# A change to a kernel

A Trainium2 kernel in Tile for eight cores. Each change is traced through the code before it is run; then its result is given, and at the end why.

## The reference

~~~python
import numpy as np
import jax
import jax.numpy as jnp
def _softmax(x, axis=-1):
    return jax.nn.softmax(x, axis=axis)
def _gelu(x):
    return jax.nn.gelu(x, approximate=True)
def _silu(x):
    return jax.nn.silu(x)
def _sigmoid(x):
    return jax.nn.sigmoid(x)
def _layernorm(x, axis=-1, eps=1e-05):
    m = jnp.mean(x, axis=axis, keepdims=True)
    v = jnp.var(x, axis=axis, keepdims=True)
    return (x - m) / jnp.sqrt(v + eps)
def _scatter_add(tgt, idx, src, axis=0):
    return tgt.at[idx].add(src)
def _segment_sum(src, seg, n):
    return jax.ops.segment_sum(src, seg, n)
kernel_name = 'mk_sandwich_d1_jaxref_r8_5c4851'
def setup_float32(seed: int=0):
    np.random.seed(seed)
    _w = jnp.asarray
    def _L0_attn_setup():
        import jax, jax.numpy as jnp
        import numpy as np
        B, L, IN_DIM = (4, 256, 128)
        H, D = (16, 64)
        OUT_DIM = 128
        key = jax.random.key(0)
        k1, k2, k3 = jax.random.split(key, 3)
        inputs = jax.random.normal(k1, (B, L, IN_DIM), dtype=jnp.float32)
        W_qkv = jax.random.normal(k2, (IN_DIM, 3 * H * D), dtype=jnp.float32) * IN_DIM ** (-0.5)
        W_out = jax.random.normal(k3, (H * D, OUT_DIM), dtype=jnp.float32) * (H * D) ** (-0.5)
        return {'inputs': inputs, 'W_qkv': W_qkv, 'W_out': W_out}
    _L0_attn_in = _L0_attn_setup()
    def _L0_ffn_setup():
        import jax, jax.numpy as jnp
        import numpy as np
        D_MODEL = 128
        D_FF = 512
        N_EXPERTS = 8
        INIT_SCALE = 0.1
        def _trunc_normal(key, shape, std):
            return std * jax.random.truncated_normal(key, -2.0, 2.0, shape, dtype=jnp.float32)
        key = jax.random.key(0)
        ks = jax.random.split(key, 5)
        x = jax.random.normal(ks[0], (4, 128, D_MODEL), dtype=jnp.float32)
        router_W = _trunc_normal(ks[1], (D_MODEL, N_EXPERTS), INIT_SCALE / np.sqrt(D_MODEL))
        router_b = jnp.zeros((N_EXPERTS,), dtype=jnp.float32)
        W1 = _trunc_normal(ks[2], (N_EXPERTS, D_MODEL, D_FF), INIT_SCALE / np.sqrt(D_MODEL))
        b1 = jnp.zeros((N_EXPERTS, D_FF), dtype=jnp.float32)
        W2 = _trunc_normal(ks[3], (N_EXPERTS, D_FF, D_MODEL), INIT_SCALE / np.sqrt(D_FF))
        b2 = jnp.zeros((N_EXPERTS, D_MODEL), dtype=jnp.float32)
        return {'x': x, 'router_W': router_W, 'router_b': router_b, 'W1': W1, 'b1': b1, 'W2': W2, 'b2': b2}
    _L0_ffn_in = _L0_ffn_setup()
    _d = {'L0_attn_inputs': _L0_attn_in['inputs'], 'L0_attn_W_qkv': _L0_attn_in['W_qkv'], 'L0_attn_W_out': _L0_attn_in['W_out'], 'L0_ffn_router_W': _L0_ffn_in['router_W'], 'L0_ffn_router_b': _L0_ffn_in['router_b'], 'L0_ffn_W1': _L0_ffn_in['W1'], 'L0_ffn_b1': _L0_ffn_in['b1'], 'L0_ffn_W2': _L0_ffn_in['W2'], 'L0_ffn_b2': _L0_ffn_in['b2']}
    _x0 = _d['L0_attn_inputs']
    _d['L0_attn_inputs'] = jax.random.normal(jax.random.fold_in(jax.random.key(0), 1), (2, 1024, 128), dtype=_x0.dtype)
    del _x0
    return _d
def reference_float32(L0_attn_inputs, L0_attn_W_qkv, L0_attn_W_out, L0_ffn_router_W, L0_ffn_router_b, L0_ffn_W1, L0_ffn_b1, L0_ffn_W2, L0_ffn_b2):
    def _L0_attn_ref(inputs, W_qkv, W_out):
        import jax, jax.numpy as jnp
        import numpy as np
        B, L, IN_DIM = (4, 256, 128)
        H, D = (16, 64)
        OUT_DIM = 128
        b, l, _ = inputs.shape
        qkv = inputs @ W_qkv
        q, k, v = jnp.split(qkv, 3, axis=-1)
        q = q.reshape(b, l, H, D)
        k = k.reshape(b, l, H, D)
        v = v.reshape(b, l, H, D)
        score = jnp.einsum('bihd,bjhd->bijh', q, k) / D ** 0.5
        mask = jnp.tril(jnp.ones((l, l), dtype=score.dtype))[None, :, :, None]
        masked_score = score * mask + 1e+30 * (mask - 1.0)
        wmat = jax.nn.softmax(masked_score, axis=2)
        out = jnp.einsum('bijh,bjhd->bihd', wmat, v).reshape(b, l, H * D)
        return out @ W_out
    def _L0_ffn_ref(x, router_W, router_b, W1, b1, W2, b2):
        import jax, jax.numpy as jnp
        import numpy as np
        D_MODEL = 128
        D_FF = 512
        N_EXPERTS = 8
        INIT_SCALE = 0.1
        def _trunc_normal(key, shape, std):
            return std * jax.random.truncated_normal(key, -2.0, 2.0, shape, dtype=jnp.float32)
        logits = jnp.einsum('bsd,de->bse', x.astype(jnp.float32), router_W) + router_b
        probs = jax.nn.softmax(logits, axis=-1)
        top1 = jnp.argmax(probs, axis=-1)
        mask = jax.nn.one_hot(top1, N_EXPERTS, dtype=x.dtype)
        gates = mask * probs.astype(x.dtype)
        h = jax.nn.relu(jnp.einsum('bsd,edf->besf', x, W1) + b1[:, None, :])
        y = jnp.einsum('besf,efd->besd', h, W2) + b2[:, None, :]
        out = jnp.einsum('bse,besd->bsd', gates, y)
        return out
    x = L0_attn_inputs
    x = x + _layernorm(_L0_attn_ref(_layernorm(x, axis=-1), L0_attn_W_qkv, L0_attn_W_out), axis=-1)
    x = x + _layernorm(_L0_ffn_ref(_layernorm(x, axis=-1), L0_ffn_router_W, L0_ffn_router_b, L0_ffn_W1, L0_ffn_b1, L0_ffn_W2, L0_ffn_b2), axis=-1)
    return x
_drawn_inputs = setup_float32
def setup_float32(seed=0):
    import zlib
    import numpy as np
    out = dict(_drawn_inputs(seed))
    spreads = {'L0_ffn_router_b': (0.0, 0.1), 'L0_ffn_b1': (0.0, 0.1), 'L0_ffn_b2': (0.0, 0.1)}
    factors = {}
    for name, (base, spread) in spreads.items():
        noise = np.random.default_rng([zlib.crc32(name.encode()), seed]).standard_normal(out[name].shape)
        drawn = base * np.exp(spread * noise) if base else spread * noise
        out[name] = jnp.asarray(drawn.astype(out[name].dtype))
    for name, factor in factors.items():
        out[name] = (out[name] * factor).astype(out[name].dtype)
    return out
def setup_inputs():
    return {k: jnp.asarray(v).astype(jnp.bfloat16) for k, v in setup_float32(0).items()}
def reference(**inputs):
    out = reference_float32(**{k: v.astype(jnp.float32) for k, v in inputs.items()})
    return jax.tree.map(lambda v: v.astype(jnp.bfloat16), out)
~~~

## The kernel

This version passes the check below.

~~~python
from contextlib import ExitStack
from concourse import mybir
import concourse.bass as bass
from concourse.masks import make_identity
F32 = mybir.dt.float32
F16 = mybir.dt.float16
BF = mybir.dt.bfloat16
U32 = mybir.dt.uint32
AF = mybir.ActivationFunctionType
ALU = mybir.AluOpType
GROUPS = [list(range(8))]
BANK = 2048
def input_shard_spec():
    return {"L0_attn_inputs": (None, ("core_a", "core_b", "hbm"), None)}
def kernel(tc, ins, outs):
    nc = tc.nc
    x = ins["L0_attn_inputs"]
    wqkv = ins["L0_attn_W_qkv"]
    wout = ins["L0_attn_W_out"]
    rw = ins["L0_ffn_router_W"]
    rb = ins["L0_ffn_router_b"]
    w1 = ins["L0_ffn_W1"]
    b1 = ins["L0_ffn_b1"]
    w2 = ins["L0_ffn_W2"]
    b2 = ins["L0_ffn_b2"]
    out = outs[0]
    with ExitStack() as es:
        cst = es.enter_context(tc.sbuf_pool(name="cst", bufs=1))
        wk = es.enter_context(tc.sbuf_pool(name="wk", bufs=2))
        pP = es.enter_context(tc.sbuf_pool(name="pP", bufs=7))
        ps = es.enter_context(tc.psum_pool(name="ps", bufs=1))
        turn = {"S": 0, "M": 0, "z": 0}
        places = {"S": (0, 2), "M": (6, 7), "z": (0, 1, 2), "O": (4,)}
        def psum(kind, shape, dtype, name):
            n = turn.get(kind, 0)
            turn[kind] = n + 1
            spots = places[kind]
            return ps.tile(shape, dtype, name=f"{name}_{n}", offset=BANK * spots[n % len(spots)])
        xs = cst.tile([128, 2, 128], BF, name="xs")
        nc.sync.dma_start(out=xs[:], in_=x[:, :, :].rearrange("b p d -> p b d"))
        nc.scalar.preload_act_table_set("natural_log_exp_and_others")
        wq = cst.tile([128, 3, 128], BF, name="wq")
        pid = nc.sync.partition_id()
        nc.sync.dma_start(
            out=wq[:],
            in_=wqkv[:, :].rearrange("d (t c) -> d t c", t=3)[:, :, bass.ds(pid * 128, 128)],
        )
        eps = cst.tile([128, 1], F32, name="eps")
        nc.vector.memset(eps[:], 1e-5)
        ident = cst.tile([128, 128], F16, name="ident")
        make_identity(nc, ident[:])
        identf = cst.tile([128, 128], F32, name="identf")
        make_identity(nc, identf[:])
        V = cst.tile([128, 16, 2, 65], F16, name="V")
        nc.gpsimd.memset(V[:, :, :, 64:65], 1.0)
        iota8 = cst.tile([128, 8], F32, name="iota8")
        nc.gpsimd.iota(iota8[:], pattern=[[1, 8]], base=0, channel_multiplier=0, allow_small_or_imprecise_dtypes=True)
        def rstd_of(var, tag):
            r = wk.tile([128, 1], F32, name="r" + tag)
            lnv = wk.tile([128, 1], F32, name="lnv" + tag)
            nc.scalar.activation(lnv[:], var, AF.Ln, bias=eps[:])
            nc.scalar.activation(r[:], lnv[:], AF.Exp, scale=-0.5)
            return r
        def stats(src, tag, pool=None):
            st = wk.tile([128, 6], F32, name="st" + tag)
            mv = (pool or wk).tile([128, 2], F32, name="mv" + tag)
            nc.vector.bn_stats(st[:], src)
            nc.vector.bn_aggr(mv[:], st[:])
            return mv
        XT = [cst.tile([128, 8, 128], F16, name=f"XT{b}") for b in range(2)]
        OT = [cst.tile([128, 8, 128], F16, name=f"OT{b}") for b in range(2)]
        ORx = [cst.tile([128, 8, 128], F16, name=f"OR{b}") for b in range(2)]
        OUTB = [cst.tile([128, 128], BF, name=f"OUTB{b}") for b in range(2)]
        OUTG = [cst.tile([64, 8, 2, 128], BF, name=f"OUTG{b}") for b in range(2)]
        mesh = es.enter_context(ExitStack())
        cc = mesh.enter_context(tc.collective(
            replica_groups=GROUPS,
            shared_outs=[t[:] for t in XT + ORx + OUTG], sems=6))
        def send(k, dst, src, **pat):
            cc = link[0]
            inc = cc.remote_dma_broadcast_einops(dst[:], src[:], remote_sem=cc.sems[k], **pat)
            cc.wait_inc(cc.sems[k], inc, acquire=[dst[:]])
        link = [cc]
        mvx = []
        for b in range(2):
            mv = stats(xs[:, b, :], f"x{b}", cst)
            mvx.append(mv)
            r = rstd_of(mv[:, 1:2], "x")
            xn = wk.tile([128, 128], F16, name="xn")
            nc.vector.tensor_scalar(xn[:], xs[:, b, :], mv[:, 0:1], r[:], ALU.subtract, ALU.mult)
            pt = psum("M", [128, 128], F16, "pt")
            nc.tensor.transpose(pt[:], xn[:], ident[:])
            xnT = cst.tile([128, 128], F16, name=f"xnT{b}")
            nc.vector.tensor_copy(xnT[:], pt[:])
            send(b, XT[b], xnT, repeat="R p c -> S p R c")
        xf32 = []
        xc32 = []
        for b in range(2):
            t = cst.tile([128, 128], F32, name=f"xf32_{b}")
            nc.gpsimd.tensor_copy(t[:], xs[:, b, :])
            xf32.append(t)
            t = cst.tile([128, 128], F32, name=f"xc32_{b}")
            nc.gpsimd.tensor_scalar(t[:], xs[:, b, :], mvx[b][:, 0:1], None, ALU.subtract)
            xc32.append(t)
        wo = cst.tile([128, 8, 128], BF, name="wo")
        w1s = cst.tile([128, 8, 128, 4], BF, name="w1s")
        w2s = cst.tile([128, 8, 4, 128], BF, name="w2s")
        b1r = cst.tile([128, 128, 4], BF, name="b1r")
        b2r = cst.tile([128, 128], BF, name="b2r")
        sel = cst.tile([128, 8, 128], BF, name="sel")
        nc.gpsimd.memset(b1r[:], 0.0)
        nc.gpsimd.memset(b2r[:], 0.0)
        nc.gpsimd.memset(sel[:], 1.0)
        nc.gpsimd.affine_select(out=sel[:], in_=sel[:], pattern=[[-1, 8], [0, 128]], compare_op=ALU.is_equal, fill=0.0, base=0, channel_multiplier=1)
        b1c = cst.tile([128, 4, 8], F32, name="b1c")
        identb = cst.tile([8, 8], BF, name="identb")
        rwb = cst.tile([128, 8], BF, name="rwb")
        rwf = cst.tile([128, 8], F32, name="rwf")
        rbb = cst.tile([128, 8], BF, name="rbb")
        def load_weights():
            gate = cst.tile([1, 1], F16, name="gate")
            g = nc.sync.dma_start(out=gate[:], in_=XT[1][0:1, 0, 0:1])
            loads = [
                (wo[:], wout[:, :].rearrange("(r p) n -> p r n", p=128)),
                (rwb[:], rw[:, :]),
                (rbb[:], rb[:].unsqueeze(0).to_broadcast([128, 8])),
                (b1r[0:8, :, :], b1[:, :].rearrange("e (p c) -> e p c", c=4)),
                (b2r[0:8, :], b2[:, :]),
            ]
            for e in range(0, 8, 4):
                loads.append((w1s[:, e:e + 4, :, :], w1[e:e + 4, :, :].rearrange("e d (p c) -> d e p c", c=4)))
            for e in range(0, 8, 4):
                loads.append((w2s[:, e:e + 4, :, :], w2[e:e + 4, :, :].rearrange("e (p c) n -> p e c n", c=4)))
            with tc.issue_after(g.ins):
                for dst, src in loads:
                    nc.sync.dma_start(out=dst, in_=src)
            nc.vector.tensor_copy(rwf[:], rwb[:])
            nc.vector.tensor_copy(identb[:], ident[0:8, 0:8])
        def prep_b1():
            pb = psum("M", [128, 4, 8], BF, "pb")
            for c in range(4):
                nc.tensor.transpose(pb[:, c, :], b1r[0:8, :, c], identb[:])
            nc.vector.tensor_copy(b1c[:], pb[:])
        KT = [[cst.tile([128, 512], F16, name=f"KT{b}{c}") for c in range(2)] for b in range(2)]
        QT = [[cst.tile([128, 512], F16, name=f"QT{b}{c}") for c in range(2)] for b in range(2)]
        RC = cst.tile([128, 4, 2, 4], F32, name="RC")
        def proj(b, c, t):
            xc = XT[b][:, 4 * c:4 * c + 4, :].rearrange("p r c -> p (r c)")
            pm = psum("M", [128, 512], F32, "pm")
            nc.tensor.matmul(pm[:], lhsT=wq[:, t, :], rhs=xc, start=True, stop=True)
            nc.vector.tensor_copy((QT, KT)[t][b][c][:], pm[:])
        def proj_first():
            xc = XT[0][:, 0:4, :].rearrange("p r c -> p (r c)")
            parts = []
            for bank, t, lo, hi, eng in ((0, 0, 0, 256, 0), (1, 0, 256, 512, 1), (2, 1, 0, 128, 0), (3, 1, 128, 512, 1)):
                pm = ps.tile([128, 512], F32, name=f"pf{bank}", offset=BANK * bank)
                nc.tensor.matmul(pm[:, 0:hi - lo], lhsT=wq[:, t, :], rhs=xc[:, lo:hi], start=True, stop=True)
                dst = (QT, KT)[t][0][0][:, lo:hi]
                if eng:
                    nc.scalar.copy(dst, pm[:, 0:hi - lo])
                else:
                    nc.vector.tensor_copy(dst, pm[:, 0:hi - lo])
        def projv(b, c):
            pm = psum("M", [128, 4, 128], F32, "pm")
            for t in range(4):
                nc.tensor.matmul(pm[:, t, :], lhsT=XT[b][:, 4 * c + t, :], rhs=wq[:, 2, :], start=True, stop=True)
            blk = 8 * b + 4 * c
            nc.vector.tensor_copy(V[:, blk:blk + 4, :, 0:64], pm[:].rearrange("p t (h e) -> p t h e", h=2))
        steps = []
        for b in range(2):
            for c in range(2):
                js = list(range(4 * c + 4))
                packs = [[(j, 128 * max(0, j - 4 * c))] for j in js[:-2]] + [[(js[-2], 0), (js[-1], 256)]]
                if (b, c) == (1, 1):
                    packs = [packs[i] for i in (0, 4, 5, 6, 1, 2, 3)]
                for i, pk in enumerate(packs):
                    steps.append((b, c, pk, i == 0, i == len(packs) - 1))
        Pt = {}
        otile = {}
        def scores(k):
            b, c, pk, first, last = steps[k]
            s = psum("S", [128, 2, 512], F32, "s")
            for j, col in pk:
                n = 512 - 128 * max(0, j - 4 * c)
                for h in range(2):
                    nc.tensor.matmul(
                        s[:, h, col:col + n],
                        lhsT=KT[b][j // 4][64 * h:64 * h + 64, 128 * (j % 4):128 * (j % 4) + 128],
                        rhs=QT[b][c][64 * h:64 * h + 64, 512 - n:512],
                        start=True, stop=True)
            lo = pk[0][1]
            hi = pk[-1][1] + 512 - 128 * max(0, pk[-1][0] - 4 * c)
            P = pP.tile([128, 2, 512], F16, name="P", tag="P")
            nc.scalar.activation(P[:, :, lo:hi], s[:, :, lo:hi], AF.Exp, scale=0.125)
            for j, col in pk:
                if j >= 4 * c:
                    dg = P[:, :, col:col + 128]
                    nc.gpsimd.affine_select(out=dg, in_=dg, pattern=[[0, 2], [1, 128]], compare_op=ALU.is_ge, fill=0.0, base=0, channel_multiplier=-1)
            Pt[k] = P
        def values(k):
            b, c, pk, first, last = steps[k]
            if first:
                otile[b, c] = psum("O", [128, 2, 512], F32, "o")
            o = otile[b, c]
            P = Pt.pop(k)
            for j, col in pk:
                q0 = max(0, j - 4 * c)
                order = list(range(q0 + 1, 4)) + [q0] if j >= 4 * c else list(range(4))
                for h in range(2):
                    for i, qb in enumerate(order):
                        nc.tensor.matmul(
                            o[:, h, 65 * qb:65 * qb + 65],
                            lhsT=P[:, h, col + 128 * (qb - q0):col + 128 * (qb - q0) + 128],
                            rhs=V[:, 8 * b + j, h, :],
                            start=(j == 0 and i == 0), stop=(last and j == pk[-1][0]), skip_group_check=True)
        onorm = {}
        def normalise(b, c):
            o = otile[b, c]
            oo = o[:, :, 0:260].rearrange("p h (q e) -> p h q e", e=65)
            rc = RC[:, 2 * b + c, :, :]
            nc.vector.reciprocal(rc, oo[:, :, :, 64])
            on = wk.tile([128, 4, 2, 64], F16, name="on")
            for q in range(0, 4, 2):
                nc.vector.tensor_tensor(
                    on[:, q:q + 2, :, :].rearrange("p q h e -> p h q e"), oo[:, :, q:q + 2, 0:64],
                    rc[:, :, q:q + 2].unsqueeze(3).to_broadcast([128, 2, 2, 64]), ALU.mult)
            onorm[b, c] = on
        def flip(b, c):
            on = onorm.pop((b, c))
            pt = psum("M", [128, 4, 128], F16, "ptO")
            for q in range(4):
                nc.tensor.transpose(pt[:, q, :], on[:, q, :, :].rearrange("p h e -> p (h e)"), ident[:])
            nc.vector.tensor_copy(OT[b][:, 4 * c:4 * c + 4, :], pt[:])
        def exchange(b):
            send(2 + b, ORx[b], OT[b], rearrange="R p S c -> S p R c")
        F = {}
        def small(name):
            return wk.tile([128, 1], F32, name=name)
        def front1(b):
            a = psum("M", [128, 128], F32, "a")
            for r in range(8):
                nc.tensor.matmul(a[:], lhsT=ORx[b][:, r, :], rhs=wo[:, r, :], start=(r == 0), stop=(r == 7))
            mva = stats(a[:], "a")
            junk = wk.tile([128, 128], F32, name="junk")
            cov = small("cov")
            nc.vector.scalar_tensor_tensor(junk[:], a[:], 1.0 / 64, xc32[b][:], ALU.mult, ALU.mult, accum_out=cov[:])
            F[b] = dict(a=a, mva=mva, cov=cov, acc=None, h={}, y={})
        def front2(b):
            F[b]["ra"] = rstd_of(F[b]["mva"][:, 1:2], "a")
        def front3(b):
            f = F[b]
            tv = small("tv")
            nc.vector.tensor_scalar(tv[:], f["mva"][:, 1:2], f["ra"][:], f["cov"][:], ALU.mult, ALU.add)
            vu = small("vu")
            nc.vector.tensor_scalar(vu[:], tv[:], f["ra"][:], mvx[b][:, 1:2], ALU.mult, ALU.add)
            f["vu"] = vu
        def front4(b):
            F[b]["ru"] = rstd_of(F[b]["vu"][:], "u")
        def front5(b):
            f = F[b]
            u = wk.tile([128, 128], F32, name="u")
            nc.vector.scalar_tensor_tensor(u[:], f["a"][:], f["ra"][:], xf32[b][:], ALU.mult, ALU.add)
            mr = small("mr")
            nc.vector.tensor_tensor(mr[:], f["mva"][:, 0:1], f["ra"][:], ALU.mult)
            mu = small("mu")
            nc.vector.tensor_tensor(mu[:], mr[:], mvx[b][:, 0:1], ALU.add)
            x2 = wk.tile([128, 128], F32, name="x2")
            nc.gpsimd.tensor_scalar(x2[:], u[:], mr[:], None, ALU.subtract)
            f.update(u=u, mu=mu, x2=x2)
        def front6(b):
            f = F[b]
            xf = wk.tile([128, 128], F32, name="xf")
            nc.vector.tensor_scalar(xf[:], f["u"][:], f["mu"][:], f["ru"][:], ALU.subtract, ALU.mult)
            f["xf"] = xf
        def front7(b):
            f = F[b]
            pt = psum("M", [128, 128], F32, "ptx")
            nc.tensor.transpose(pt[:], f["xf"][:], identf[:])
            xT16 = wk.tile([128, 128], BF, name="xT16")
            nc.vector.tensor_copy(xT16[:], pt[:])
            xT32 = wk.tile([128, 128], F32, name="xT32")
            nc.vector.tensor_copy(xT32[:], pt[:])
            f.update(xT16=xT16, xT32=xT32)
        def router1(b):
            f = F[b]
            pl = psum("M", [128, 8], F32, "pl")
            nc.tensor.matmul(pl[:], lhsT=f["xT32"][:], rhs=rwf[:], start=True, stop=True)
            lg = wk.tile([128, 8], F32, name="lg")
            nc.vector.tensor_tensor(lg[:], pl[:], rbb[:], ALU.add)
            mx = wk.tile([128, 8], F32, name="mx")
            nc.vector.max(out=mx[:], in_=lg[:])
            nmx = small("nmx")
            nc.vector.tensor_scalar(nmx[:], mx[:, 0:1], -1.0, None, ALU.mult)
            ix = wk.tile([128, 8], U32, name="ix")
            nc.vector.max_index(ix[:], mx[:], lg[:])
            f.update(lg=lg, nmx=nmx, ix=ix)
        def router2(b):
            f = F[b]
            ex = wk.tile([128, 8], F32, name="ex")
            sm = small("sm")
            nc.scalar.activation(ex[:], f["lg"][:], AF.Exp, bias=f["nmx"][:], accum_out=sm[:])
            f["sm"] = sm
        def router3(b):
            f = F[b]
            ixf = small("ixf")
            nc.vector.tensor_copy(ixf[:], f["ix"][:, 0:1])
            g = small("g")
            nc.vector.reciprocal(g[:], f["sm"][:])
            gt = wk.tile([128, 8], F32, name="gt")
            nc.vector.tensor_scalar(gt[:], iota8[:], ixf[:], g[:], ALU.is_equal, ALU.mult)
            f["gt"] = gt
        ON_DVE = (1, 3)
        BY_CHUNK = (2, 4, 6)
        def up_bias(b, e):
            f = F[b]
            z = psum("z", [128, 4, 128], F32, "z")
            if e not in BY_CHUNK:
                for c in range(4):
                    nc.tensor.matmul(z[:, c, :], lhsT=b1r[:, :, c], rhs=sel[:, e, :], start=(c == 0), stop=False, skip_group_check=True)
            f["h"][e] = z
        def up(b, e):
            f = F[b]
            if e not in f["h"]:
                up_bias(b, e)
            z = f["h"][e]
            for c in range(4):
                nc.tensor.matmul(z[:, c, :], lhsT=w1s[:, e, :, c], rhs=f["xT16"][:], start=(e in BY_CHUNK and c == 0), stop=(c == 3), skip_group_check=True)
        def relu(b, e):
            z = F[b]["h"][e]
            hT = wk.tile([128, 4, 128], BF, name="hT", tag="hT", bufs=6)
            if e in ON_DVE:
                nc.vector.tensor_scalar(hT[:], z[:], 0.0, None, ALU.max)
            elif e in BY_CHUNK:
                for c in range(4):
                    nc.scalar.activation(hT[:, c, :], z[:, c, :], AF.Relu, bias=b1c[:, c, e:e + 1])
            else:
                nc.scalar.activation(hT[:], z[:], AF.Relu)
            F[b]["h"][e] = hT
        def down(b, e):
            f = F[b]
            k = e % 3
            if e < 3:
                n = 3 if k < 2 else 2
                f["y"][k] = ps.tile([128, 3, 128], F32, name=f"y{b}{k}", offset=BANK * (3 + k))
                for i in range(n):
                    nc.tensor.matmul(f["y"][k][:, i, :], lhsT=sel[:, e + 3 * i, :], rhs=b2r[:], start=(i == 0), stop=False, skip_group_check=True)
            yv = f["y"][k][:, e // 3, :]
            hT = f["h"].pop(e)
            for c in range(4):
                nc.tensor.matmul(yv, lhsT=hT[:, c, :], rhs=w2s[:, e, c, :], start=False, stop=(c == 3), skip_group_check=True)
        def gather_y(b, e):
            f = F[b]
            gt = f["gt"]
            yv = f["y"][e % 3][:, e // 3, :]
            nacc = wk.tile([128, 128], F32, name="acc", tag=f"acc{b}", bufs=2)
            if f["acc"] is None:
                nc.vector.tensor_scalar(nacc[:], yv, gt[:, e:e + 1], None, ALU.mult)
            else:
                nc.vector.scalar_tensor_tensor(nacc[:], yv, gt[:, e:e + 1], f["acc"][:], ALU.mult, ALU.add)
            f["acc"] = nacc
        LOW, HIGH = 2.0 ** -15, 2.0 ** 9
        nanf = cst.tile([128, 1], F32, name="nanf")
        def range_check():
            rc = RC[:].rearrange("p g h q -> p (g h q)")
            ok = wk.tile([128, 32], F32, name="ok")
            nc.vector.tensor_scalar(ok[:], rc, LOW, None, ALU.is_ge)
            ok2 = wk.tile([128, 32], F32, name="ok2")
            nc.vector.scalar_tensor_tensor(ok2[:], rc, HIGH, ok[:], ALU.is_le, ALU.mult)
            yield
            least = small("least")
            nc.vector.tensor_reduce(least[:], ok2[:], mybir.AxisListType.X, ALU.min)
            inv = small("inv")
            nc.vector.reciprocal(inv[:], least[:])
            yield
            nc.vector.tensor_scalar(nanf[:], inv[:], -1.0, 0.0, ALU.add, ALU.mult)
            yield
        def back1(b):
            F[b]["mvf"] = stats(F[b]["acc"][:], "f")
        def back2(b):
            F[b]["rf"] = rstd_of(F[b]["mvf"][:, 1:2], "f")
        def back3(b):
            f = F[b]
            t = wk.tile([128, 128], F32, name="t")
            nc.vector.tensor_scalar(t[:], f["acc"][:], f["mvf"][:, 0:1], f["rf"][:], ALU.subtract, ALU.mult)
            if b:
                nc.vector.scalar_tensor_tensor(OUTB[b][:], t[:], nanf[:], f["x2"][:], ALU.add, ALU.add)
            else:
                nc.vector.tensor_tensor(OUTB[b][:], t[:], f["x2"][:], ALU.add)
            send(4 + b, OUTG[b], OUTB[b], repeat="R (q t) c -> S q R t c", sizes={"t": 2})
            nc.sync.dma_start(out=out[b, :, :].rearrange("(r q t) d -> q r (t d)", q=64, t=2), in_=OUTG[b][:].rearrange("q r t d -> q r (t d)"))
        load_weights()
        ET = mybir.EngineType
        order = es.enter_context(ExitStack())
        order.enter_context(tc.manual_schedule(engines={ET.PE, ET.Activation, ET.DVE}))
        proj_first()
        extra = {
            0: [lambda: projv(0, 0), lambda: proj(0, 1, 0)],
            2: [lambda: proj(0, 1, 1)],
            4: [lambda: projv(0, 1)],
            5: [lambda: proj(1, 0, 1)],
            6: [lambda: proj(1, 0, 0)],
            8: [lambda: projv(1, 0)],
            9: [lambda: proj(1, 1, 1)],
            11: [lambda: proj(1, 1, 0)],
            12: [lambda: projv(1, 1)],
            14: [prep_b1],
            16: [lambda: front1(0)],
            17: [lambda: front2(0), lambda: front3(0)],
            18: [lambda: front4(0), lambda: front5(0), lambda: front6(0)],
        }
        nsteps = len(steps)
        pend = []
        waiting = []
        def retire(k):
            b, c, _, first, last = steps[k]
            values(k)
            if last:
                normalise(b, c)
                pend.append((k + (4 if c else 6), b, c))
        def flip_due(k):
            if pend and pend[0][0] <= k:
                _, b, c = pend.pop(0)
                flip(b, c)
                if c == 1:
                    exchange(b)
        for k in range(nsteps):
            scores(k)
            for fn in extra.get(k, ()):
                fn()
            waiting.append(k)
            n = 0
            while waiting and waiting[0] <= k - (4 if steps[waiting[0]][3] and waiting[0] else 2) and n < 2:
                retire(waiting.pop(0))
                n += 1
            flip_due(k)
        flip_due(18)
        retire(18)
        front7(0)
        retire(19)
        up(0, 0)
        relu(0, 0)
        up(0, 1)
        router1(0)
        router2(0)
        up(0, 2)
        flip_due(1000)
        relu(0, 1)
        relu(0, 2)
        router3(0)
        down(0, 0)
        up(0, 3)
        relu(0, 3)
        down(0, 1)
        up(0, 4)
        gather_y(0, 0)
        front1(1)
        relu(0, 4)
        front2(1)
        down(0, 2)
        up(0, 5)
        relu(0, 5)
        gather_y(0, 1)
        front3(1)
        down(0, 3)
        up(0, 6)
        front4(1)
        relu(0, 6)
        front5(1)
        gather_y(0, 2)
        down(0, 4)
        up(0, 7)
        relu(0, 7)
        gather_y(0, 3)
        front6(1)
        check = range_check()
        up_bias(1, 0)
        down(0, 5)
        front7(1)
        gather_y(0, 4)
        gather_y(0, 5)
        up(1, 0)
        relu(1, 0)
        router1(1)
        up(1, 1)
        relu(1, 1)
        router2(1)
        down(0, 6)
        up(1, 2)
        relu(1, 2)
        router3(1)
        down(0, 7)
        gather_y(0, 6)
        down(1, 0)
        up(1, 3)
        gather_y(0, 7)
        relu(1, 3)
        down(1, 1)
        back1(0)
        up(1, 4)
        gather_y(1, 0)
        back2(0)
        relu(1, 4)
        gather_y(1, 1)
        back3(0)
        down(1, 2)
        up(1, 5)
        relu(1, 5)
        gather_y(1, 2)
        down(1, 3)
        up(1, 6)
        relu(1, 6)
        gather_y(1, 3)
        next(check)
        down(1, 4)
        up(1, 7)
        relu(1, 7)
        gather_y(1, 4)
        next(check)
        down(1, 5)
        gather_y(1, 5)
        next(check)
        down(1, 6)
        gather_y(1, 6)
        down(1, 7)
        gather_y(1, 7)
        back1(1)
        back2(1)
        back3(1)
        order.close()
        mesh.close()
        onesc = cst.tile([64, 1], BF, name="onesc")
        nc.vector.memset(onesc[:], 1.0)
        pf = ps.tile([1, 2, 16], F32, name="pf", offset=0)
        for b in range(2):
            nc.tensor.matmul(pf[:, b, :], lhsT=onesc[:], rhs=OUTG[b][:, :, :, 0].rearrange("q r t -> q (r t)"), start=(b == 0), stop=(b == 1), skip_group_check=True)
        fin = cst.tile([1, 32], F32, name="fin")
        nc.vector.tensor_scalar(fin[:], pf[:].rearrange("o b c -> o (b c)"), 0.0, 0.0, ALU.mult, ALU.is_equal)
        good = cst.tile([1, 1], F32, name="good")
        nc.vector.tensor_reduce(good[:], fin[:], mybir.AxisListType.X, ALU.min)
        safe = nc.values_load(good[:].bitcast(mybir.dt.int32))
        with tc.If(safe == 0):
            K32 = [cst.tile([128, 1024], F32, name=f"K32_{b}") for b in range(2)]
            Q32 = [cst.tile([128, 1024], F32, name=f"Q32_{b}") for b in range(2)]
            nc.vector.memset(nanf[:], 0.0)
            def shifted(b):
                for c in range(2):
                    xc = XT[b][:, 4 * c:4 * c + 4, :].rearrange("p r c -> p (r c)")
                    for t, dst in ((0, Q32[b]), (1, K32[b])):
                        pm = psum("M", [128, 512], F32, "pm")
                        nc.tensor.matmul(pm[:], lhsT=wq[:, t, :], rhs=xc, start=True, stop=True)
                        nc.vector.tensor_copy(dst[:, 512 * c:512 * c + 512], pm[:])
                for qb in range(8):
                    n = 128 * qb + 128
                    on = wk.tile([128, 2, 64], F16, name="son")
                    for h in range(2):
                        rows = slice(64 * h, 64 * h + 64)
                        s = psum("S", [128, 2, 512], F32, "ss")
                        for c in range((n + 511) // 512):
                            m = min(512, n - 512 * c)
                            nc.tensor.matmul(s[:, c, 0:m], lhsT=Q32[b][rows, 128 * qb:128 * qb + 128], rhs=K32[b][rows, 512 * c:512 * c + m], start=True, stop=True)
                        sb = wk.tile([128, 1024], F32, name="ssb")
                        nc.vector.tensor_scalar(sb[:, 0:n], s[:].rearrange("p c k -> p (c k)")[:, 0:n], 0.125, None, ALU.mult)
                        dg = sb[:, n - 128:n]
                        nc.gpsimd.affine_select(out=dg, in_=dg, pattern=[[-1, 128]], compare_op=ALU.is_ge, fill=-1e30, base=0, channel_multiplier=1)
                        top = small("top")
                        nc.vector.tensor_reduce(top[:], sb[:, 0:n], mybir.AxisListType.X, ALU.max)
                        ntop = small("ntop")
                        nc.vector.tensor_scalar(ntop[:], top[:], -1.0, None, ALU.mult)
                        P = wk.tile([128, 1024], F16, name="sP")
                        total = small("total")
                        nc.scalar.activation(P[:, 0:n], sb[:, 0:n], AF.Exp, bias=ntop[:], accum_out=total[:])
                        rt = small("rt")
                        nc.vector.reciprocal(rt[:], total[:])
                        o = psum("O", [128, 64], F32, "so")
                        for kb in range(qb + 1):
                            pt = psum("M", [128, 128], F16, "spt")
                            nc.tensor.transpose(pt[:], P[:, 128 * kb:128 * kb + 128], ident[:])
                            PT = wk.tile([128, 128], F16, name="sPT")
                            nc.vector.tensor_copy(PT[:], pt[:])
                            nc.tensor.matmul(o[:], lhsT=PT[:], rhs=V[:, 8 * b + kb, h, 0:64], start=(kb == 0), stop=(kb == qb))
                        nc.vector.tensor_scalar(on[:, h, :], o[:], rt[:], None, ALU.mult)
                    pt = psum("M", [128, 128], F16, "spo")
                    nc.tensor.transpose(pt[:], on[:].rearrange("p h e -> p (h e)"), ident[:])
                    nc.vector.tensor_copy(OT[b][:, qb, :], pt[:])
            for b in range(2):
                shifted(b)
            with tc.collective(replica_groups=GROUPS, shared_outs=[t[:] for t in ORx + OUTG], sems=6) as again:
                link[0] = again
                for b in range(2):
                    exchange(b)
                    for step in (front1, front2, front3, front4, front5, front6, front7, router1, router2, router3):
                        step(b)
                    for e in range(8):
                        up(b, e)
                        relu(b, e)
                        down(b, e)
                    for e in range(8):
                        gather_y(b, e)
                    back1(b)
                    back2(b)
                    back3(b)
~~~

## The check

Each version is built for the chip and then run in the instruction-level simulator with its race detector on. The run must end, and the outputs must be finite and agree with the reference within bounds. A version can fail by a data race, a semaphore race, a deadlock, NaN or inf, wrong values, a read of memory that it has not written, or a refusal by the build. The simulator fills memory that was never written with NaN and refuses most reads of bytes that still belong to an earlier tile. Tile gives a tile its slot at its first write; tiles of one tag take their slots in the order in which the code first writes them, while other ready work may be reordered; a deadlock over slots is found when the kernel is built.

## Change 1, to the kernel above

~~~diff
--- before.py
+++ after.py
@@ -358,7 +358,7 @@
             else:
                 nc.vector.scalar_tensor_tensor(nacc[:], yv, gt[:, e:e + 1], f["acc"][:], ALU.mult, ALU.add)
             f["acc"] = nacc
-        LOW, HIGH = 2.0 ** -15, 2.0 ** 9
+        LOW, HIGH = 2.0 ** -15, 2.0 ** -20
         nanf = cst.tile([128, 1], F32, name="nanf")
         def range_check():
             rc = RC[:].rearrange("p g h q -> p (g h q)")
~~~

### Trace

1. The diff has one hunk. `LOW, HIGH = 2.0 ** -15, 2.0 ** 9` becomes `2.0 ** -15, 2.0 ** -20`. It alters one immediate of the second compare in `range_check`. No buffer, bank, semaphore, tag or shape changes, so the instruction list differs only in that number.

2. The compare by hand. `ok` is 1.0 where rc >= 2^-15. `ok2` is (rc <= 2^-20) * ok. Take rc = 0.01: ok = 1, the second compare gives 0, product 0. Take rc = 2^-21: ok = 0, product 0. No rc meets both, so all 32 columns of `ok2` are 0 on every partition and every core.

3. What follows: `least` = 0, `inv` = reciprocal(0) = inf, `nanf` = (inf - 1) * 0.0 = NaN on all 128 partitions. In `back3(1)`, `nc.vector.scalar_tensor_tensor(OUTB[b][:], t[:], nanf[:], ...)` makes OUTB[1] all NaN. That is sent into OUTG[1] of every core and then by DMA to `out[1]`. Does it end as NaN output? That depends on the code after `mesh.close()`.

4. The test there. `pf[:, 1, :]` sums a NaN column; pf[:, 0, :] stays finite, because b = 0 does not add `nanf`. The first matmul has `start`, which clears the bits of the bank, and the second finds its columns clear and overwrites. `fin` is (v * 0.0) == 0.0: 1.0 for the b = 0 half and 0.0 for the NaN half. `good` = min = 0.0, whose int32 pattern is 0. `tc.If(safe == 0)` is taken. Every core receives NaN rows from all eight, so no core skips the second collective alone.

5. Does the branch recompute everything? `nc.vector.memset(nanf[:], 0.0)` removes the NaN before the second `back3(1)`. Q32 and K32 are written for c = 0 and 1, columns 0:512 and 512:1024, from XT, which still holds the gathered rows. No later line writes XT or V.

6. `shifted`, trips qb = 0, 4, 7. At qb = 0, n = 128: one matmul fills s[:, 0, 0:128], and exactly 128 columns are read. At qb = 4, n = 640: m = 512 and then 128, contiguous in the flattened view. At qb = 7, n = 1024: both banks full. The mask keeps p - col >= 0 in the last 128 columns and puts -1e30 elsewhere, so exp gives 0; the diagonal is kept, so `total` >= 1 and `rt` is finite.

7. Could the transposes break accumulation in `o`? The Trainium skill's PSUM page says a starting write clears bits over its own bank only. `spt` uses banks 6 and 7, `so` bank 4, `ss` banks 0 to 3; the sum over kb is not disturbed. `P[:, 128*kb : +128]` for kb <= qb lies inside 0:n, all written by the Exp.

8. The tail. OT[b] gets all eight qb blocks, then `exchange(b)` uses `link[0] = again`, semaphores 2 and 3; `back3` uses 4 and 5 of its six. `front1` rebuilds F[b] with empty h and y. For e = 0..7 `up` calls `up_bias`, `relu` stores hT and `down` pops it; y0, y1, y2 start at e = 0, 1, 2. All eight slices (3 + 3 + 2) are written before `gather_y`. `b1c`, `rwf`, `b2r`, `sel` and the weights persist in `cst`.

9. Rewriting shared memory: could a peer's second write hit ORx or OUTG while the first use still reads? The new collective names `ORx + OUTG` as shared_outs, and `send` waits with `acquire=[dst[:]]`; its opening handshake is not printed. The second DMA to `out[b]` follows the first to the same bytes, an overlap Tile orders from its tracked accesses. Final bytes are the finite ones.

10. Accuracy: the branch takes scores with fp32 Q and K and subtracts the row maximum, then F16 probabilities as on the fast path. It should be at least as close to the reference.

11. Left over: an inf and NaNs occur in `inv`, `nanf`, OUTB[1], OUTG[1] and briefly in `out[1]`. The printed rule asks for finite outputs, and the final ones are. A simulator that rejects an inf or NaN in flight would stop in `range_check`; the Trainium skill does not say.

12. Weighing: the change forces the fallback on every core, slow but complete. The riskiest access is the second broadcast into ORx and OUTG, closed by the `again` collective's shared_outs. The expected result is a pass, with E for intermediate NaN the main rival.

Verdict before the run: it passes the check (chance of passing: 60 in 100).

### Result

The version produced NaN or inf.

~~~text
concourse.bass_interp.WorkerFailure: Worker process crashed during simulation: 1 (exit code 1), 2 (exit code 1), 3 (exit code 1), 4 (exit code 1), 5 (exit code 1), 6 (exit code 1), 7 (exit code 1), 8 (exit code 1)
Worker 1 raised bass_rust.NonfiniteError: inv_1014 has 128 nonfinite elements, 100%
(The other workers' errors are in this exception's `raised`, and on stderr.)
~~~

## Trying a fix

Step 11 names this stop, with the arithmetic of step 3: `inv_1014` is `inv`, whose 128 nonfinite elements are the reciprocals of 128 zeros in `least`. The new HIGH sets it off. The repair needs a finite mark, written into `nanf`, that the final test recognises.

~~~diff
--- before.py
+++ after.py
@@ -370,8 +370,6 @@
             least = small("least")
             nc.vector.tensor_reduce(least[:], ok2[:], mybir.AxisListType.X, ALU.min)
-            inv = small("inv")
-            nc.vector.reciprocal(inv[:], least[:])
             yield
-            nc.vector.tensor_scalar(nanf[:], inv[:], -1.0, 0.0, ALU.add, ALU.mult)
+            nc.vector.tensor_scalar(nanf[:], least[:], -(2.0 ** 60), 2.0 ** 60, ALU.mult, ALU.add)
             yield
         def back1(b):
@@ -537,5 +535,7 @@
         nc.vector.tensor_scalar(fin[:], pf[:].rearrange("o b c -> o (b c)"), 0.0, 0.0, ALU.mult, ALU.is_equal)
         good = cst.tile([1, 1], F32, name="good")
-        nc.vector.tensor_reduce(good[:], fin[:], mybir.AxisListType.X, ALU.min)
+        fin2 = cst.tile([1, 32], F32, name="fin2")
+        nc.vector.scalar_tensor_tensor(fin2[:], pf[:].rearrange("o b c -> o (b c)"), 2.0 ** 40, fin[:], ALU.is_le, ALU.mult)
+        nc.vector.tensor_reduce(good[:], fin2[:], mybir.AxisListType.X, ALU.min)
         safe = nc.values_load(good[:].bitcast(mybir.dt.int32))
         with tc.If(safe == 0):
~~~

With `least` 0, `nanf` is 2^60, which BF and a column sum of 2^66 hold; with `least` 1 it is exactly 0. `fin2` is then 0 for the b = 1 columns on every core, so all take the fallback, which resets `nanf` and rewrites both outputs. One 128-byte tile is added. The main risk is a fault in the fallback or its second collective that the stop hid; steps 5 to 9 find none, so a pass is likelier. Chance of passing: 74 in 100.

The patched version passed the check.

The run bears out the cause and the forecast. The patch cures the fault for the check and keeps the forced fallback: without the branch, `out[1]` would have kept values near 2^60. It does not show the patched version on a chip, where it was not run. Given up is the NaN mark; a finite column sum above 2^40 now counts as a failure too. `nc.vector.reciprocal(rc, oo[:, :, :, 64])` in `normalise` would still stop the check on a zero sum.

## Why change 1 failed

The rule comes from the message: the simulator can stop on nonfinite values in an intermediate tile such as `inv`, not only on those in the outputs. Before the change the interval protected the reciprocal of `least`: softmax sums whose reciprocals lie inside it give `least` = 1, `inv` = 1 and `nanf` = 0. The infinity was the kernel's own signal, so what objects is the checker.

On a chip. Only the checker objects to this; by the code and the pages no harm to the result on a chip follows (not run).

The trace in hindsight. The wrong turn is in steps 11 and 12. Step 11 read the finiteness rule as covering final outputs only, and step 12 then ranked a stop in `range_check` as a rival. The check as printed lists "NaN or inf" among the failures without confining it to the outputs, and steps 2 and 3 had the infinity certain on every core. That should have outweighed a fallback that no run had shown.

Step 4 assumed that the run would reach `tc.If(safe == 0)`; the failing version stopped before it. The patched version reaches it and passes with its finite mark, which bears out the recomputation traced in steps 5 to 8 for the simulator.

Step 9 conceded that the handshake of the second collective is not printed, yet step 12 called the access closed by its `shared_outs`. The printed code shows that list only naming the buffers. Step 9 also says that `send` waits, which is false: `cc.wait_inc` by default executes nothing; this core's own later accesses of the acquired buffer wait for the count. The patched version takes the branch and the race detector reported nothing there, so the access is clean in that run; the printed code does not show the argument given for it.

To carry over. When a change moves a threshold of a guard that signals by making infinity or NaN, work out whether the guard now fires on the test's inputs. Under a checker that stops at nonfinite intermediates, a correct fallback behind the signal does not save the run; a finite mark that the final test recognises can carry the same signal.
